# A change to a kernel

A Trainium2 kernel in Tile for eight cores. Each change is traced through the code before it is run; then its result is given, and at the end why.

## The inputs

From the reference program:

~~~python
kernel_name = 'mk_seq_preln_d2_jaxref_r8_324883'
~~~

The reference program's inputs, by name, type and shape, before any split over the cores:

~~~text
L0_attn_x: bfloat16 [2, 1024, 256]
L0_attn_W_attn: bfloat16 [256, 768]
L0_attn_W_proj: bfloat16 [256, 256]
L0_attn_lambda_q1: bfloat16 [256]
L0_attn_lambda_k1: bfloat16 [256]
L0_attn_lambda_q2: bfloat16 [256]
L0_attn_lambda_k2: bfloat16 [256]
L0_ffn_W_syn: bfloat16 [1024, 256]
L0_ffn_b_syn: bfloat16 [1024]
L0_ffn_W_out: bfloat16 [256, 1024]
L0_ffn_b_out: bfloat16 [256]
L0_ffn_gamma: bfloat16 [256]
L0_ffn_beta: bfloat16 [256]
L1_attn_Wq: bfloat16 [256, 2048]
L1_attn_Wk: bfloat16 [256, 2048]
L1_attn_Wv: bfloat16 [256, 2048]
L1_attn_Wo: bfloat16 [2048, 256]
L1_attn_bo: bfloat16 [256]
L1_ffn_w1: bfloat16 [256, 256]
L1_ffn_w3: bfloat16 [256, 256]
L1_ffn_w2: bfloat16 [256, 256]
L1_ffn_wr: bfloat16 [8, 256]
~~~

## The kernel

This version passes the check below. Parts that the changes do not touch are left out, as marked.

~~~python
import ml_dtypes
import numpy as np
import concourse.bass as bass
import concourse.tile as tile
from concourse import mybir
BF = mybir.dt.bfloat16
F32 = mybir.dt.float32
ALU = mybir.AluOpType
ACT = mybir.ActivationFunctionType
AX = mybir.AxisListType
LAM_INIT = 0.2
EPS = 1e-5
AIM = 93.5
GAIN3 = 0.6
ZAIM = 1.33
DENS = 1024 * 0.1647
GROUP = [list(range(8))]
def input_shard_spec():
    return {"L0_attn_x": ("core_a", None, None)}
def _consts():
    ident = np.eye(128, dtype=np.float32)
    sel = np.zeros((2, 2, 2, 128, 128), np.float32)
    for p in range(2):
        for a in range(2):
            for g in range(2):
                for d in range(8):
                    qr = g * 64 + (2 * p + a) * 8 + d
                    kr = 32 + qr
                    e = 64 * a + g * 8 + d
                    sel[0, p, 0, qr, e] = 1
                    sel[0, p, 1, qr, e + 16] = 1
                    sel[0, p, 0, qr, e + 48] = 1
                    sel[1, p, 0, kr, e] = 1
                    sel[1, p, 0, kr, e + 16] = 1
                    sel[1, p, 1, kr, e + 48] = 1
    mats = [ident] + [sel[q, p, l] for q in range(2) for p in range(2) for l in range(2)]
    bfc = np.concatenate(mats, axis=1).astype(ml_dtypes.bfloat16)
    sc = 8 ** -0.5
# ... lines 39 to 49 left out
    for r in (32, 33, 96, 97):
        f[r, 2] = 1.0
    f[:, 3:131] = ident
    f[:, 131:148] = np.arange(17)
    bm = np.zeros((8, 128, 2), np.float32)
# ... lines 55 to 57 left out
def kernel(tc, ins, outs):
# ... lines 59 to 66 left out
    PE, V, S, G = nc.tensor, nc.vector, nc.scalar, nc.gpsimd
    pid_v = nc.vector.partition_id()
    b4_v = nc.vector.snap((pid_v // 4) * 4)
    with tc.sbuf_pool(name="sb", bufs=1) as sb, tc.sbuf_pool(name="wk", bufs=2) as wk, \
            tc.psum_pool(name="ps", bufs=2) as ps:
        def ps_s(dt=F32, w=1024):
            return ps.tile([128, w], dt, name="s", tag="s", bufs=2)
        def ps_t(dt=F32, w=512):
            return ps.tile([128, w], dt, name="t", tag="t", bufs=3)
        def ps_o(dt=F32, w=512):
            return ps.tile([128, w], dt, name="o", tag="o", bufs=1)
        def ps_m(dt=F32, w=512):
            return ps.tile([128, w], dt, name="m", tag="t", bufs=3)
        ET = mybir.EngineType
# ... lines 81 to 83 left out
        xb = sb.tile([128, 8, 256], BF, name="xb", tag="J4")
        idb = sb.tile([128, 128], BF, name="idb")
# ... lines 86 to 90 left out
        cb = sb.tile([128, bfc_np.shape[1]], BF, name="cb")
        fc = sb.tile([128, fc_np.shape[1]], F32, name="fc")
        lamv = sb.tile([128, 4, 2], BF, name="lamv")
# ... lines 94 to 98 left out
        wst = sb.tile([128, 2, 192], BF, name="wst")
# ... lines 100 to 107 left out
        wsw = sb.tile([128, 4096], BF, name="wsw", tag="W8")
        wsyn = wsw[:, 0:2048].rearrange("p (t d) -> p t d", t=8)
        wout = wsw[:, 2048:4096].rearrange("p (t d) -> p t d", t=2)
        nc.sync.dma_start(out=wsyn, in_=ins["L0_ffn_W_syn"].rearrange("(t p) d -> p t d", p=128))
        nc.sync.dma_start(out=wout, in_=ins["L0_ffn_W_out"].rearrange("(t p) d -> p t d", p=128))
        bm = sb.tile([128, 2], F32, name="bm")
        nc.sync.dma_start(out=bm[:], in_=bm_d[bass.ds(pid_s, 1)].rearrange("o p c -> (o p) c"))
        xo = sb.tile([128, 2, 256], BF, name="xo")
        nc.sync.dma_start(out=xo[:], in_=x[0, bass.ds(j_s * 256, 256), :].rearrange("(t p) e -> p t e", p=128))
        wpj = sb.tile([128, 2, 256], BF, name="wpj")
        nc.sync.dma_start(out=wpj[:], in_=ins["L0_attn_W_proj"].rearrange("(k p) n -> p k n", p=128))
        bs8 = sb.tile([128, 8], BF, name="bs8")
        nc.sync.dma_start(out=bs8[:], in_=ins["L0_ffn_b_syn"].rearrange("(p c) -> p c", c=8))
        bsr = sb.tile([64, 1024], BF, name="bsr")
# ... lines 122 to 124 left out
        w132 = sb.tile([128, 3, 2, 256], BF, name="w132")
        for i, n in enumerate(("w1", "w3", "w2")):
            nc.sync.dma_start(out=w132[:, i], in_=ins["L1_ffn_" + n].rearrange("(t p) d -> p t d", p=128))
        wr = sb.tile([8, 256], BF, name="wr")
        nc.sync.dma_start(out=wr[:], in_=ins["L1_ffn_wr"][:])
        vecs = sb.tile([128, 4, 256], BF, name="vecs")
        for i, n in enumerate(("L0_ffn_b_out", "L0_ffn_gamma", "L0_ffn_beta", "L1_attn_bo")):
            nc.sync.dma_start(out=vecs[:, i, :], in_=ins[n][:].partition_broadcast(128))
        wqkv = sb.tile([128, 3, 2, 2048], BF, name="wqkv")
        for i, n in enumerate(("Wk", "Wv", "Wq")):
            nc.sync.dma_start(out=wqkv[:, i], in_=ins["L1_attn_" + n].rearrange("(k p) n -> p k n", p=128))
        hsel = sb.tile([64, 2048], BF, name="hsel")
        nc.sync.dma_start(out=hsel[:], in_=hs_d[:])
        wo = sb.tile([128, 16, 256], BF, name="wo")
        nc.sync.dma_start(out=wo[:], in_=ins["L1_attn_Wo"].rearrange("(k p) n -> p k n", p=128))
        ident = idb[:]
        def sel(q, p, l):
            o = 128 * (1 + q * 4 + p * 2 + l)
            return cb[:, o:o + 128]
        identf = fc[:, 3:131]
        onesm = sb.tile([128, 128], BF, name="onesm")
        V.memset(onesm[:], 1.0 / 256)
        onesf = sb.tile([128, 128], F32, name="onesf")
        V.memset(onesf[:], 1.0)
        epst = sb.tile([128, 1], F32, name="epst")
        V.memset(epst[:], EPS)
        onesb5 = onesm[:].unsqueeze(1).to_broadcast([128, 4, 128])
        def busy(n):
            wp = ps_t()
            for i in range(n):
                PE.matmul(wp[:].rearrange("p (a b) -> p a b", a=4), onesm[:], onesb5, start=True, stop=True)
        busy(6)
        zt, qbz = [], []
        for i in range(2):
            z_ = sb.tile([128, 2, 2, 64], BF, name=f"ztile{i}")
            G.memset(z_[:], 0.0)
            zt.append(z_)
            b_ = sb.tile([128, 2, 128], BF, name=f"qbz{i}")
            qbz.append(b_)
        kvbd = sb.tile([128, 16, 128], BF, name="kvbd")
        ksb = sb.tile([128, 512], BF, name="ksb")
        onesb = sb.tile([128, 1], BF, name="onesb")
        G.memset(onesb[:], 1.0)
        vaug = sb.tile([128, 8, 4, 17], BF, name="vaug")
        G.memset(vaug[:, :, :, 16:17], 1.0)
        xT = sb.tile([128, 2, 1024], BF, name="xT", tag="E4")
        st = sb.tile([128, 8, 6], F32, name="st")
        mv = sb.tile([128, 8, 2], F32, name="mv")
        r8 = sb.tile([128, 8], F32, name="r8")
        mps = ps_o()
        wc = sb.tile([128, 2, 192], F32, name="wc")
        whi = sb.tile([128, 2, 192], BF, name="whi")
        wlo = sb.tile([128, 2, 192], BF, name="wlo")
        tps = []
        for hf in range(2):
            tp = ps_t(BF, 1024)
            tps.append(tp)
            for t in range(4):
                for k in range(2):
                    PE.transpose(tp[:, (k * 4 + t) * 128:(k * 4 + t + 1) * 128],
                                 xb[:, 4 * hf + t, k * 128:(k + 1) * 128], ident)
        for k in range(2):
            PE.matmul(mps[:, 0:192], onesm[:], wst[:, k, :], start=k == 0, stop=k == 1)
        def stats(t):
            V.bn_stats(st[:, t, :], xb[:, t, :])
        def r_half(h):
            S.activation(r8[:, 4 * h:4 * h + 4], mv[:, 4 * h:4 * h + 4, 1], ACT.Ln, bias=epst[:])
            S.activation(r8[:, 4 * h:4 * h + 4], r8[:, 4 * h:4 * h + 4], ACT.Exp, scale=-0.5)
        def xT_half(h):
            S.copy(xT[:, :, h * 512:(h + 1) * 512], tps[h][:].rearrange("p (k q) -> p k q", k=2))
        lp = wk.tile([128, 2, 2], F32, name="lp")
        G.tensor_tensor(lp[:], lamv[:, 0:4:2, :], lamv[:, 1:4:2, :], ALU.mult)
        lr = wk.tile([128, 2], F32, name="lr")
        G.tensor_tensor(lr[:], lp[:, :, 0], lp[:, :, 1], ALU.add)
        lps = ps_t()
        PE.matmul(lps[:, 0:2], onesf[:], lr[:], start=True, stop=True)
        le = wk.tile([128, 2], F32, name="le")
        lam = wk.tile([128, 1], F32, name="lam")
        svec = sb.tile([128, 1], F32, name="svec")
        rbp = [ps_t() for h in range(2)]
        qk = [ps_s() for h in range(2)]
        def qk_mm(h):
            for n, (w, k) in enumerate(((whi, 0), (whi, 1), (wlo, 0), (wlo, 1))):
                PE.matmul(qk[h][:, 0:512], w[:, k, 0:128], xT[:, k, h * 512:(h + 1) * 512],
                          start=n == 0, stop=n == 3)
        def rb_mm(h):
            for t in range(4):
                PE.matmul(rbp[h][:, t * 128:(t + 1) * 128], r8[:, 4 * h + t:4 * h + t + 1].to_broadcast([128, 128]),
                          identf, start=True, stop=True)
        for t in range(4):
            stats(t)
# ... lines 216 to 220 left out
        G.tensor_tensor(lam[:], le[:, 0:1], le[:, 1:2], ALU.subtract)
        G.tensor_scalar(lam[:], lam[:], LAM_INIT, None, ALU.add)
        G.tensor_tensor(svec[:], fc[:, 1:2], lam[:], ALU.mult)
        G.tensor_tensor(svec[:], svec[:], fc[:, 0:1], ALU.add)
# ... lines 225 to 230 left out
        stats(6)
        stats(7)
        for t in range(4, 8):
            V.bn_aggr(mv[:, t, :], st[:, t, :])
        rb_mm(0)
        qk_mm(0)
        rb = sb.tile([128, 1024], F32, name="rb", tag="B4")
        qkf = sb.tile([128, 1024], F32, name="qkf", tag="C4")
        qhi = sb.tile([128, 1024], BF, name="qhi", tag="Q2a")
        qlo = sb.tile([128, 1024], BF, name="qlo", tag="Q2b")
        def hs(h):
            return slice(h * 512, (h + 1) * 512)
        xT_half(1)
        S.activation(rb[:, hs(0)], rbp[0][:], ACT.Copy, scale=svec[:])
        V.tensor_tensor(qkf[:, hs(0)], qk[0][:, 0:512], rb[:, hs(0)], ALU.mult)
        r_half(1)
        S.copy(qhi[:, hs(0)], qkf[:, hs(0)])
        V.tensor_tensor(qlo[:, hs(0)], qkf[:, hs(0)], qhi[:, hs(0)], ALU.subtract)
        rb_mm(1)
        qk_mm(1)
        S.activation(rb[:, hs(1)], rbp[1][:], ACT.Copy, scale=svec[:])
        qa = [sb.tile([128, 1024], BF, name=f"qa{p}") for p in range(2)]
        ka = [sb.tile([128, 1024], BF, name=f"ka{p}") for p in range(2)]
        def expand(which, p, h, eng):
            dst = (qa, ka)[which][p]
            hs = slice(h * 512, (h + 1) * 512)
            e = ps_t()
            PE.matmul(e[:], sel(which, p, 0), qhi[:, hs], start=True, stop=False)
            PE.matmul(e[:], sel(which, p, 1), qlo[:, hs], start=False, stop=True)
            if eng is V:
                V.tensor_scalar(dst[:, hs], e[:], fc[:, 2:3] if which == 1 else 0.0, None, ALU.add)
            elif which == 1:
                S.activation(dst[:, hs], e[:], ACT.Identity, bias=fc[:, 2:3])
            else:
                S.copy(dst[:, hs], e[:])
        def v_proj():
            vps = ps_t()
            for t in range(8):
                for k in range(2):
                    PE.matmul(vps[:, t * 64:(t + 1) * 64], xT[:, k, t * 128:(t + 1) * 128], whi[:, k, 128:192],
                              start=k == 0, stop=k == 1)
            V.tensor_tensor(vaug[:, :, :, 0:16], vps[:].rearrange("p (t h d) -> p t h d", t=8, h=4),
                            r8[:].unsqueeze(2).unsqueeze(3).to_broadcast([128, 8, 4, 16]), ALU.mult)
        absum = sb.tile([128, 2], F32, name="absum")
        junk = sb.tile([128, 2048], BF, name="junk", tag="J4")
        sca = sb.tile([128, 2], F32, name="sca")
        thr = sb.tile([128, 2], F32, name="thr")
        nthr = sb.tile([128, 2], F32, name="nthr")
        tern = sb.tile([128, 4096], BF, name="tern", tag="T8")
        tsyn = tern[:, 0:2048]
        tout = tern[:, 2048:4096]
        ta = sb.tile([128, 2048], BF, name="ta", tag="D4")
        tb = sb.tile([128, 2048], BF, name="tb", tag="C4")
        def scales_a():
            S.activation(junk[:], wsw[:, 0:2048], ACT.Abs, accum_out=absum[:, 0:1])
            S.activation(junk[:], wsw[:, 2048:4096], ACT.Abs, accum_out=absum[:, 1:2])
        def scales_b():
            aps = ps_o()
            PE.matmul(aps[:, 0:2], onesf[:], absum[:], start=True, stop=True)
            asb = wk.tile([128, 2], F32, name="asb")
            S.copy(asb[:], aps[:, 0:2])
            G.tensor_scalar(sca[:], asb[:], 1.0 / (1024 * 256), None, ALU.mult)
            G.tensor_scalar(thr[:], sca[:], 1e-8, 0.5, ALU.add, ALU.mult)
            G.tensor_scalar(nthr[:], thr[:], -1.0, None, ALU.mult)
            G.tensor_scalar(rs1[:], sca[:, 0:1], 1e-30, None, ALU.max)
        def ternary(c, lo, hi, eng):
            sl = slice(c * 2048 + lo, c * 2048 + hi)
            eng.tensor_scalar(ta[:, lo:hi], wsw[:, sl], thr[:, c:c + 1], None, ALU.is_gt)
            eng.tensor_scalar(tb[:, lo:hi], wsw[:, sl], nthr[:, c:c + 1], None, ALU.is_lt)
            eng.tensor_tensor(tern[:, sl], ta[:, lo:hi], tb[:, lo:hi], ALU.subtract)
        tsT = sb.tile([128, 2, 1024], BF, name="tsT", tag="E4")
        toT = sb.tile([128, 8, 256], BF, name="toT")
        def tern_T(c, q, tp):
            for i in range(4 * q, 4 * q + 4):
                if c == 0:
                    k, t = i // 8, i % 8
                    src = tsyn[:, t * 256 + k * 128:t * 256 + (k + 1) * 128]
                else:
                    n, t = i // 2, i % 2
                    src = tout[:, t * 1024 + n * 128:t * 1024 + (n + 1) * 128]
                o = (i * 128) % tp.shape[1]
                PE.transpose(tp[:, o:o + 128], src, ident)
        fst = sb.tile([128, 3], F32, name="fst")
        jk8 = sb.tile([128, 8], F32, name="jk8")
        bsc = sb.tile([64, 1024], F32, name="bsc", tag="B4")
        bhl = sb.tile([64, 1024], BF, name="bhl")
        ones1 = sb.tile([64, 128], BF, name="ones1")
        rs1 = sb.tile([128, 1], F32, name="rs1")
        t0 = sb.tile([128, 1], F32, name="t0")
        sig = sb.tile([128, 1], F32, name="sig0")
        base0 = sb.tile([128, 1], F32, name="base0")
        astep = sb.tile([128, 2], F32, name="astep")
        dstep3 = sb.tile([128, 1], F32, name="dstep3")
        dstep = sb.tile([128, 1], F32, name="dstep")
        def stats_a():
            V.reciprocal(rs1[:], rs1[:])
            G.memset(ones1[:], 1.0)
            V.tensor_scalar(jk8[:], bs8[:], rs1[:], 0.0, ALU.mult, ALU.add, accum_out=fst[:, 1:2])
            V.scalar_tensor_tensor(jk8[:], jk8[:], 1.0, jk8[:], ALU.mult, ALU.mult, accum_out=fst[:, 2:3])
        def bias_ops():
            hv = (slice(0, 512), slice(512, 1024))
            for h in hv:
                yield lambda: G.tensor_scalar(bsc[:, h], bsr[:, h], rs1[0:64, :], None, ALU.mult)
            yield lambda: G.tensor_copy(bhl[:], bsc[:])
            for h in hv:
                yield lambda: G.tensor_tensor(bhl[32:33, h], bsc[32:33, h], bhl[32:33, h], ALU.subtract)
        def stats_b(sp):
            f3 = sb.tile([128, 3], F32, name="f3")
            V.tensor_scalar(f3[:], sp[:, 0:3], 1.0 / 1024, None, ALU.mult)
            nv = sb.tile([128, 1], F32, name="nv")
            V.scalar_tensor_tensor(nv[:], f3[:, 1:2], f3[:, 1:2], f3[:, 2:3], ALU.mult, ALU.subtract)
            V.tensor_tensor(nv[:], f3[:, 0:1], nv[:], ALU.subtract)
            V.tensor_scalar(nv[:], nv[:], 1e-20, None, ALU.max)
            S.activation(sig[:], nv[:], ACT.Ln)
            S.activation(sig[:], sig[:], ACT.Exp, scale=0.5)
            return f3
        def stats_c(f3):
            V.scalar_tensor_tensor(t0[:], sig[:], ZAIM, f3[:, 1:2], ALU.mult, ALU.add)
            V.scalar_tensor_tensor(base0[:], sig[:], ZAIM - AIM / DENS, f3[:, 1:2], ALU.mult, ALU.add)
            V.tensor_scalar(dstep[:], sig[:], 1.0 / DENS, None, ALU.mult)
            V.tensor_scalar(dstep3[:], sig[:], GAIN3 / DENS, None, ALU.mult)
            V.tensor_scalar(astep[:, 0:1], sig[:], AIM / DENS, None, ALU.mult)
            V.tensor_scalar(astep[:, 1:2], sig[:], GAIN3 * AIM / DENS, None, ALU.mult)
        send = sb.tile([128, 8, 128], BF, name="send")
        recv = sb.tile([128, 8, 128], BF, name="recv")
        mxs, ops, pts = {}, {}, {}
        def s_tile(n):
            u, p, h = n // 4, (n // 2) % 2, n % 2
            if u == 0:
                p, h = h, p
            if n % 4 == 0:
                mxs[u] = wk.tile([128, 2, 2, 2], F32, name="mx", tag="mx", bufs=3)
            tl = ps_s()
            for a in range(2):
                PE.matmul(tl[:, a * 512:(a + 1) * 512], qa[p][64 * a:64 * a + 64, u * 128:(u + 1) * 128],
                          ka[p][64 * a:64 * a + 64, h * 512:(h + 1) * 512], start=True, stop=True)
            V.tensor_reduce(mxs[u][:, p, :, h], tl[:].rearrange("p (a k) -> p a k", a=2), AX.X, ALU.max, negate=True)
        def z_ops(u, pp_=slice(0, 2)):
            z_ = zt[u % 2]
            mx = mxs[u]
            mm = wk.tile([128, 2, 2], F32, name="mm", tag="mm")
            V.tensor_tensor(mm[:, pp_], mx[:, pp_, :, 0], mx[:, pp_, :, 1], ALU.min)
            G.tensor_copy(z_[:, pp_, :, 32], mm[:, pp_])
            G.tensor_tensor(z_[:, pp_, :, 33], mm[:, pp_], z_[:, pp_, :, 32], ALU.subtract)
        def z_mm(u, ps_=(0, 1)):
            z_ = zt[u % 2]
            us = slice(u * 128, (u + 1) * 128)
            m = ps_m()
            for p in ps_:
                ms = slice(p * 128, (p + 1) * 128)
                PE.matmul(m[:, ms], sel(0, p, 0), qhi[:, us], start=True, stop=False)
                PE.matmul(m[:, ms], sel(0, p, 1), qlo[:, us], start=False, stop=False)
                PE.matmul(m[:, ms], z_[:, p].rearrange("p a c -> p (a c)"), ident, start=False, stop=True)
            n = len(ps_)
            S.copy(qbz[u % 2][:, ps_[0]:ps_[0] + n, :],
                   m[:, ps_[0] * 128:(ps_[0] + n) * 128].rearrange("p (b q) -> p b q", b=n))
        def st_pair(i):
            u, p, c = i // 8, (i // 4) % 2, (i // 2) % 2
            tl = [ps_t(), ps_t()]
            for kk in range(4):
                kt = 4 * c + kk
                for a in range(2):
                    r_ = slice(64 * a, 64 * a + 64)
                    PE.matmul(tl[a][:, kk * 128:(kk + 1) * 128], ka[p][r_, kt * 128:(kt + 1) * 128],
                              qbz[u % 2][r_, p, :], start=True, stop=True)
            for a in range(2):
                pt = wk.tile([128, 512], BF, name="pt", tag="pt", bufs=4)
                S.activation(pt[:], tl[a][:], ACT.Exp)
                pts[i + a] = pt
        def pv(i):
            u, p, c, a = i // 8, (i // 4) % 2, (i // 2) % 2, i % 2
            h = 2 * p + a
            if i % 8 == 0:
                ops[u] = ps_o()
            for kk in range(4):
                PE.matmul(ops[u][:, h * 17:(h + 1) * 17], pts[i][:, kk * 128:(kk + 1) * 128],
                          vaug[:, 4 * c + kk, h, :], start=(i % 8 == 0 and kk == 0),
                          stop=(i % 8 == 7 and kk == 3), skip_group_check=True)
        osbs = {}
        def finish_a(u):
            osbs[u] = wk.tile([128, 4, 17], F32, name="osb", tag="osb")
            S.copy(osbs[u][:].rearrange("p h d -> p (h d)"), ops[u][:, 0:68])
        def finish_b(u):
            osb = osbs[u]
            rcm = wk.tile([128, 2, 4], F32, name="rcm")
            rc = wk.tile([128, 4], F32, name="rc")
            V.reciprocal(rc[:], osb[:, :, 16])
            G.tensor_tensor(rcm[:], bm[:].unsqueeze(2).to_broadcast([128, 2, 4]),
                            rc[:].unsqueeze(1).to_broadcast([128, 2, 4]), ALU.mult)
            s, c = u // 2, (u % 2) * 64
            for b in range(2):
                G.tensor_tensor(send[:, 4 * b + s, c:c + 64].rearrange("p (h d) -> p h d", h=4), osb[:, :, 0:16],
                                rcm[:, b, :].unsqueeze(2).to_broadcast([128, 4, 16]), ALU.mult)
        fin = []
        V.tensor_tensor(qkf[:, hs(1)], qk[1][:, 0:512], rb[:, hs(1)], ALU.mult)
        expand(0, 0, 0, S)
        V.tensor_copy(qhi[:, hs(1)], qkf[:, hs(1)])
        expand(1, 0, 0, V)
        V.tensor_tensor(qlo[:, hs(1)], qkf[:, hs(1)], qhi[:, hs(1)], ALU.subtract)
        expand(0, 1, 0, S)
        expand(1, 1, 0, S)
        bops = bias_ops()
        zp = None
        for n in range(32 + 7):
            if n < 32:
                s_tile(n)
                if n == 29:
                    z_ops(7, slice(0, 1))
                elif n == 31:
                    z_ops(7, slice(1, 2))
                elif n % 4 == 3:
                    z_ops(n // 4)
            if n == 1:
                expand(1, 0, 1, S)
                expand(1, 1, 1, S)
            if n == 2:
                scales_a()
            if n == 3:
                v_proj()
            if n == 4:
                expand(0, 0, 1, S)
                expand(0, 1, 1, S)
            for u in fin:
                finish_b(u)
            fin = []
            if n == 32:
                z_mm(7, (0,))
            if n == 33:
                z_mm(7, (1,))
            g = n - 6
            if 0 <= g < 32:
                st_pair(2 * g)
            if 1 <= g < 33:
                for i in (2 * g - 2, 2 * g - 1):
                    pv(i)
                    if i % 8 == 7:
                        finish_a(i // 8)
                        fin.append(i // 8)
            if n % 4 == 1 and 5 <= n < 33:
                z_mm((n - 5) // 4)
            if n == 5:
                scales_b()
            if n == 7:
                stats_a()
            if n in (8, 9, 12, 13, 16):
                next(bops)()
            if n in (17, 20, 24):
                k = (17, 20, 24).index(n)
                ternary(0, k * 256, k * 256 + 256, G)
            if n == 28:
                G.memset(ksb[:], 0.0)
            if n == 32:
                ternary(0, 768, 2048, V)
                ternary(1, 0, 2048, V)
                tsp = ps_s(BF, 2048)
                zp = [ps_s()]
            if 34 <= n < 38:
                tern_T(0, n - 34, tsp)
        V.tensor_copy(tsT[:].rearrange("p a b -> p (a b)"), tsp[:])
        for u in fin:
            finish_b(u)
        S.activation(junk[:], tsyn, ACT.Abs, accum_out=fst[:, 0:1])
        zp.append(ps_s())
        def bias_mm(t):
            for h in range(2):
                PE.matmul(zp[t][:, h * 512:(h + 1) * 512], ones1[:], bhl[:, h * 512:(h + 1) * 512],
                          start=True, stop=False, skip_group_check=True)
        bias_mm(0)
        toTf = toT[:].rearrange("p a b -> p (a b)")
        for h in range(2):
            tp = ps_t(BF, 1024)
            for q in range(2):
                tern_T(1, 2 * h + q, tp)
            V.tensor_copy(toTf[:, h * 1024:(h + 1) * 1024], tp[:])
        bias_mm(1)
        with tc.collective(replica_groups=GROUP, shared_outs=[recv[:]], sems=1) as cc:
            (rs,) = cc.sems
            inc = cc.remote_dma_broadcast_einops(recv[:], send[:], remote_sem=rs, rearrange="R P S F -> S P R F")
            cc.wait_inc(rs, inc, acquire=[recv[:]])
        G.memset(kvbd[:], 0.0)
        def rstd(r, var):
            S.activation(r, var, ACT.Ln, bias=epst[:])
            S.activation(r, r, ACT.Exp, scale=-0.5)
        def transp(dst, src, eng=None):
            tp = ps_t(BF, 1024)
            for k in range(2):
                for t in range(2):
                    PE.transpose(tp[:, (k * 2 + t) * 128:(k * 2 + t + 1) * 128], src[:, t, k * 128:(k + 1) * 128],
                                 ident)
            (eng or V.tensor_copy)(dst[:].rearrange("p a b -> p (a b)"), tp[:, 0:512])
        attT = sb.tile([128, 2, 256], BF, name="attT")
        x1 = sb.tile([128, 2, 256], F32, name="x1")
        xf = sb.tile([128, 2, 256], F32, name="xf")
        xfb = sb.tile([128, 2, 256], BF, name="xfb")
        xfT = sb.tile([128, 2, 256], BF, name="xfT")
        s6 = sb.tile([128, 2, 6], F32, name="s6")
        m2 = sb.tile([128, 2, 2], F32, name="m2")
        r2 = sb.tile([128, 2], F32, name="r2")
        sp = ps_o()
        PE.matmul(sp[:, 0:3], onesf[:], fst[:], start=True, stop=True)
        f3 = stats_b(sp)
        att = sb.tile([128, 2, 256], BF, name="att")
        for t in range(2):
# ... lines 534 to 536 left out
            for k in range(2):
                PE.transpose(tp[:, k * 128:(k + 1) * 128], att[:, t, k * 128:(k + 1) * 128], ident)
            (V.tensor_copy if t == 1 else S.copy)(attT[:, :, t * 128:(t + 1) * 128],
                                                  tp[:, 0:256].rearrange("p (k q) -> p k q", k=2))
        for t in range(2):
# ... lines 542 to 549 left out
        for t in range(2):
            V.tensor_scalar(xfb[:, t, :], x1[:, t, :], m2[:, t, 0:1], r2[:, t:t + 1], ALU.subtract, ALU.mult)
            tp = ps_t(BF, 1024)
            for k in range(2):
                PE.transpose(tp[:, k * 128:(k + 1) * 128], xfb[:, t, k * 128:(k + 1) * 128], ident)
            (V.tensor_copy if t == 1 else S.copy)(xfT[:, :, t * 128:(t + 1) * 128],
                                                  tp[:, 0:256].rearrange("p (k q) -> p k q", k=2))
        for t in range(2):
            G.tensor_scalar(xf[:, t, :], x1[:, t, :], m2[:, t, 0:1], r2[:, t:t + 1], ALU.subtract, ALU.mult)
        G.tensor_tensor(xf[:], xf[:], vecs[:, 0, :].unsqueeze(1).to_broadcast([128, 2, 256]), ALU.add)
        stats_c(f3)
        for t in range(2):
            for h in range(2):
                for k in range(2):
                    PE.matmul(zp[t][:, h * 512:(h + 1) * 512], xfT[:, k, t * 128:(t + 1) * 128],
                              tsT[:, k, h * 512:(h + 1) * 512], start=False, stop=k == 1, skip_group_check=True)
        zs = sb.tile([128, 2, 1024], F32, name="zs", tag="Q8")
        jv = sb.tile([128, 1024], BF, name="jv", tag="Q2a")
        js = sb.tile([128, 1024], BF, name="js", tag="Q2b")
        zm = sb.tile([128, 2, 1024], F32, name="zm", tag="A8")
        cand = sb.tile([128, 2, 72], F32, name="cand")
        m17 = sb.tile([128, 2, 17], F32, name="m17")
        cn = sb.tile([128, 2, 4], F32, name="cn")
        tt = sb.tile([128, 2, 3], F32, name="tt")
        ntt = sb.tile([128, 2, 3], F32, name="ntt")
        dd = sb.tile([128, 2, 3], F32, name="dd")
        thz = sb.tile([128, 2], F32, name="thz")
        zb = sb.tile([128, 2, 1024], BF, name="zb", tag="D4")
        for t in range(2):
            S.copy(zb[:, t, :], zp[t][:])
        for t in range(2):
            S.copy(zs[:, t, :], zp[t][:])
        def count(t, n, thr_):
            V.tensor_scalar(jv[:], zb[:, t, :], thr_, None, ALU.is_ge, ALU.add, accum_out=cn[:, t, n:n + 1])
        def step(t, n):
            base = base0[:] if n == 0 else dd[:, t, n - 1:n]
            V.tensor_scalar(tt[:, t, n:n + 1], cn[:, t, n:n + 1], dstep3[:] if n == 2 else dstep[:], base,
                            ALU.mult, ALU.add)
            if n < 2:
                V.tensor_scalar(dd[:, t, n:n + 1], tt[:, t, n:n + 1], astep[:, n:n + 1], None, ALU.subtract)
        hid = sb.tile([128, 2, 1024], BF, name="hid", tag="B4")
        hT = sb.tile([128, 8, 256], BF, name="hT", tag="C4")
        def segmax(t, g):
            V.max(cand[:, t, g * 8:(g + 1) * 8], zm[:, t, g * 128:(g + 1) * 128])
        def mask(t):
            if t == 1:
                G.tensor_tensor(zm[:, t, :], js[:], zs[:, t, :], ALU.mult)
                return
            V.scalar_tensor_tensor(zm[:, t, :], zs[:, t, :], tt[:, t, 2:3], zs[:, t, :], ALU.is_lt, ALU.mult)
        def exact(t):
            S.activation(js[:], zp[t][:], ACT.Sign, bias=tt[:, t, 2:3], scale=-1.0, accum_out=cn[:, t, 3:4])
        def pick_ops(t):
            yield lambda: V.max(m17[:, t, 1:9], cand[:, t, 0:64])
            yield lambda: V.tensor_scalar(dd[:, t, 2:3], cn[:, t, 3:4], 0.5, 102.0 - 512.0, ALU.mult, ALU.add)
            yield lambda: V.match_replace(zm[:, t, 0:64], m17[:, t, 1:9], cand[:, t, 0:64], 0.0)
            yield lambda: V.max(m17[:, t, 9:17], zm[:, t, 0:64])
            yield lambda: V.scalar_tensor_tensor(cand[:, t, 0:17], fc[:, 131:148], dd[:, t, 2:3], m17[:, t, :],
                                                 ALU.is_equal, ALU.mult, accum_out=thz[:, t:t + 1])
            yield lambda: V.tensor_scalar(thz[:, t:t + 1], thz[:, t:t + 1], 0.0, None, ALU.max)
        yps = {}
        def hid_T(t):
            yps[t] = ps_o() if t == 0 else ps_m()
            for h in range(2):
                tp = ps_s(BF, 2048)
                for n in range(4):
                    c = (4 * h + n) * 128
                    PE.transpose(tp[:, n * 128:(n + 1) * 128], hid[:, t, c:c + 128], ident)
                S.copy(hT[:, 4 * h:4 * h + 4, t * 128:(t + 1) * 128],
                       tp[:, 0:512].rearrange("p (n q) -> p n q", n=4))
            for n in range(8):
                PE.matmul(yps[t][:, 0:256], hT[:, n, t * 128:(t + 1) * 128], toT[:, n, :], start=n == 0, stop=n == 7)
        def make_hid(t):
            V.scalar_tensor_tensor(hid[:, t, :], zs[:, t, :], thz[:, t:t + 1], zs[:, t, :], ALU.is_ge, ALU.mult)
        x2 = sb.tile([128, 2, 256], F32, name="x2")
        hb = sb.tile([128, 2, 256], BF, name="hb")
        sc2 = sb.tile([128, 1], F32, name="sc2")
        G.tensor_tensor(sc2[:], sca[:, 0:1], sca[:, 1:2], ALU.mult)
        G.tensor_tensor(x1[:], x1[:], vecs[:, 2, :].unsqueeze(1).to_broadcast([128, 2, 256]), ALU.add)
        ys = [wk.tile([128, 256], F32, name="y", tag="y") for t in range(2)]
        def ln_stats(t, src):
            V.bn_stats(s6[:, t, :], src)
            V.bn_aggr(m2[:, t, :], s6[:, t, :])
            rstd(r2[:, t:t + 1], m2[:, t, 1:2])
        def y_a(t):
            V.scalar_tensor_tensor(ys[t][:], yps[t][:, 0:256], sc2[:], xf[:, t, :], ALU.mult, ALU.add)
            ln_stats(t, ys[t][:])
            V.scalar_tensor_tensor(ys[t][:], ys[t][:], m2[:, t, 0:1], vecs[:, 1, :], ALU.subtract, ALU.mult)
        def y_b(t):
            V.scalar_tensor_tensor(x2[:, t, :], ys[t][:], r2[:, t:t + 1], x1[:, t, :], ALU.mult, ALU.add)
            ln_stats(t, x2[:, t, :])
        def y_c(t):
            V.tensor_scalar(hb[:, t, :], x2[:, t, :], m2[:, t, 0:1], r2[:, t:t + 1], ALU.subtract, ALU.mult)
        def cnt(t, n):
            count(t, n, t0[:] if n == 0 else tt[:, t, n - 1:n])
# ... lines 644 to 681 left out
        hbT = sb.tile([128, 2, 256], BF, name="hbT")
        transp(hbT, hb)
        man.__exit__(None, None, None)
        kn = sb.tile([128, 2, 2048], BF, name="kn", tag="T8")
        vn = sb.tile([128, 2, 2048], BF, name="vn", tag="W8")
        qT = sb.tile([128, 16, 256], BF, name="qT", tag="Q8")
        def proj(i, t, c, eng):
            pp = ps_s()
            for h in range(2):
                cs = c * 1024 + h * 512
                for k in range(2):
                    PE.matmul(pp[:, h * 512:(h + 1) * 512], hbT[:, k, t * 128:(t + 1) * 128],
                              wqkv[:, i, k, cs:cs + 512], start=k == 0, stop=k == 1)
            dst = (kn, vn)[i][:, t, c * 1024:(c + 1) * 1024]
            if eng is V:
                (V.tensor_scalar(dst, pp[:], 0.0, None, ALU.max) if i == 0 else V.tensor_copy(dst, pp[:]))
            else:
                S.activation(dst, pp[:], ACT.Relu if i == 0 else ACT.Copy)
        def qproj(g, eng):
            pp = ps_s()
            for i in range(4):
                f = g * 4 + i
                for k in range(2):
                    PE.matmul(pp[:, i * 256:(i + 1) * 256], wqkv[:, 2, k, f * 128:(f + 1) * 128], hbT[:, k, :],
                              start=k == 0, stop=k == 1)
            dst = qT[:, g * 4:(g + 1) * 4, :].rearrange("p a b -> p (a b)")
            if eng is V:
                V.tensor_scalar(dst, pp[:], 0.0, None, ALU.max)
            else:
                S.activation(dst, pp[:], ACT.Relu)
        kvs = sb.tile([128, 16, 64], BF, name="kvs")
        kva = [sb.tile([128, 8, 512], BF, name=f"kva{c}", tag=f"ex{c}") for c in range(2)]
        ksall = sb.tile([128, 8, 16], F32, name="ksall")
        def gather(dst, src):
            with tc.collective(replica_groups=GROUP, shared_outs=[dst], sems=1) as cc:
                (rs,) = cc.sems
                inc = cc.remote_dma_broadcast_einops(dst, src, remote_sem=rs, repeat="R p f -> S p R f")
                cc.wait_inc(rs, inc, acquire=[dst])
        def kv_half(c):
            pp = ps_s()
            for i in range(8):
                hp = c * 8 + i
                for t in range(2):
                    PE.matmul(pp[:, i * 128:(i + 1) * 128], kn[:, t, hp * 128:(hp + 1) * 128],
                              vn[:, t, hp * 128:(hp + 1) * 128], start=t == 0, stop=t == 1)
            pv_ = pp[:].rearrange("p (a b e) -> p a b e", a=8, b=2)
            V.tensor_copy(kvs[0:64, c * 8:c * 8 + 8, :], pv_[0:64, :, 0, :])
            S.copy(kvs[64:128, c * 8:c * 8 + 8, :], pv_[64:128, :, 1, :])
            gather(kva[c][:], kvs[:, c * 8:c * 8 + 8, :].rearrange("p a e -> p (a e)"))
        man = tc.manual_schedule(engines={ET.PE, ET.Activation, ET.DVE})
# ... lines 732 to 735 left out
        proj(0, 1, 1, S)
        ksp = ps_m()
        proj(1, 0, 0, V)
        for hp in range(16):
            for t in range(2):
                PE.matmul(ksp[:, hp:hp + 1], kn[:, t, hp * 128:(hp + 1) * 128], onesb[:, 0:1],
                          start=t == 0, stop=t == 1)
        kss = sb.tile([128, 16], F32, name="kss")
# ... lines 744 to 753 left out
        ksum = sb.tile([128, 16], F32, name="ksum")
# ... lines 755 to 758 left out
        def ksum_half(c):
            k01 = sb.tile([128, 2, 512], BF, name=f"k01{c}")
            V.tensor_tensor(k01[:], kva[c][:, bass.ds(b4_v, 2), :], kva[c][:, bass.ds(b4_v + 2, 2), :], ALU.add)
            k01v = k01[:].rearrange("p r (a e) -> p r a e", a=8)
            for hf in range(2):
                prt = slice(64 * hf, 64 * hf + 64)
                V.tensor_tensor(kvbd[prt, c * 8:c * 8 + 8, 64 * hf:64 * hf + 64], k01v[prt, 0], k01v[prt, 1], ALU.add)
        ksum_half(0)
        dn = ps_o()
        for t in range(2):
            for hp in range(16):
                PE.matmul(dn[:, t * 32:(t + 1) * 32], qT[:, hp, t * 128:(t + 1) * 128], ksb[:, hp * 32:(hp + 1) * 32],
                          start=hp == 0, stop=hp == 15)
        rd = sb.tile([128, 2, 32], F32, name="rd")
        rdb = sb.tile([128, 2, 2, 32], BF, name="rdb")
        V.tensor_scalar(rd[:].rearrange("p t h -> p (t h)"), dn[:, 0:64], 1e-6, None, ALU.max)
        V.reciprocal(rd[:], rd[:])
        V.tensor_copy(rdb[:, :, 0, :], rd[:])
        V.tensor_tensor(rdb[:, :, 1, :], rd[:], rdb[:, :, 0, :], ALU.subtract)
        w132T = sb.tile([128, 3, 2, 256], BF, name="w132T")
        for i in range(3):
            tp = ps_t(BF, 1024)
            for k in range(2):
                for t in range(2):
                    PE.transpose(tp[:, (k * 2 + t) * 128:(k * 2 + t + 1) * 128],
                                 w132[:, i, t, k * 128:(k + 1) * 128], ident)
            S.activation(w132T[:, i].rearrange("p a b -> p (a b)"), tp[:, 0:512], ACT.Copy,
                         scale=1.0 if i == 0 else 0.5)
        wrT = sb.tile([128, 2, 8], BF, name="wrT")
        tp = ps_t(BF, 1024)
        for k in range(2):
            PE.transpose(tp[:, k * 8:(k + 1) * 8], wr[:, k * 128:(k + 1) * 128], ident[0:8, 0:8])
        S.copy(wrT[:].rearrange("p a b -> p (a b)"), tp[:, 0:16])
        rtp = ps_t(BF, 1024)
        for t in range(2):
            PE.transpose(rtp[0:64, t * 128:(t + 1) * 128], rdb[:, t].rearrange("p a h -> p (a h)"), ident)
        rdT = sb.tile([64, 256], BF, name="rdT")
        V.tensor_copy(rdT[:], rtp[0:64, 0:256])
        oT = sb.tile([128, 16, 256], BF, name="oT", tag="W8")
        bcs = sb.tile([128, 2, 1024], F32, name="bcs", tag="A8")
        wops = [ps_o(), ps_m()]
        def wo_mm(g):
            for n in range(g * 4, g * 4 + 4):
                for t in range(2):
                    PE.matmul(wops[t][:, 0:256], oT[:, n, t * 128:(t + 1) * 128], wo[:, n, :],
                              start=n == 0, stop=n == 15)
        def out_mm(g):
            pp = ps_s()
            for i in range(4):
                hp = g * 4 + i
                PE.matmul(pp[:, i * 256:(i + 1) * 256], kvbd[:, hp, :], qT[:, hp, :], start=True, stop=True)
            return pp
        def bc_mm(g):
            for h in range(2):
                bp = ps_t()
                for i in range(2):
                    hp = g * 4 + 2 * h + i
                    PE.matmul(bp[:, i * 256:(i + 1) * 256], hsel[:, hp * 128:(hp + 1) * 128], rdT[:],
                              start=True, stop=True)
                S.copy(bcs[:, g % 2, h * 512:(h + 1) * 512], bp[:])
        outp = {}
        def norm(g):
            V.tensor_tensor(oT[:, g * 4:(g + 1) * 4, :].rearrange("p a b -> p (a b)"), outp[g][:],
                            bcs[:, g % 2, :], ALU.mult)
# ... lines 823 to 838 left out
        wo_mm(3)
        man.__exit__(None, None, None)
        x3 = sb.tile([128, 2, 256], F32, name="x3")
        x3b = sb.tile([128, 2, 256], BF, name="x3b")
        h3 = sb.tile([128, 2, 256], BF, name="h3")
        for t in range(2):
            pp = wops[t]
            G.tensor_tensor(x2[:, t, :], x2[:, t, :], vecs[:, 3, :], ALU.add)
            V.tensor_tensor(x3[:, t, :], pp[:, 0:256], x2[:, t, :], ALU.add)
            S.copy(x3b[:, t, :], x3[:, t, :])
            V.bn_stats(s6[:, t, :], x3[:, t, :])
            V.bn_aggr(m2[:, t, :], s6[:, t, :])
            rstd(r2[:, t:t + 1], m2[:, t, 1:2])
            V.tensor_scalar(h3[:, t, :], x3[:, t, :], m2[:, t, 0:1], r2[:, t:t + 1], ALU.subtract, ALU.mult)
        xall = sb.tile([128, 8, 512], BF, name="xall", tag="ex0")
# ... lines 854 to 864 left out
        h3T = sb.tile([128, 2, 256], BF, name="h3T")
        transp(h3T, h3)
        def silu2(dst, src, w):
            e = wk.tile([128, w], F32, name="sig", tag="sig")
            S.activation(e[:], src, ACT.Tanh, scale=0.5)
            V.scalar_tensor_tensor(dst, e[:], 1.0, src, ALU.add, ALU.mult)
        h1T = sb.tile([128, 2, 256], BF, name="h1T")
# ... lines 872 to 876 left out
        silu2(h1T[:].rearrange("p a b -> p (a b)"), pp[:], 512)
        lg = ps_m()
        gt = sb.tile([128, 2, 8], BF, name="gt")
        for t in range(2):
# ... lines 881 to 883 left out
        ls = wk.tile([128, 2, 8], F32, name="ls")
        V.tensor_copy(ls[:].rearrange("p a b -> p (a b)"), lg[:, 0:16])
        for t in range(2):
            m8 = wk.tile([128, 8], F32, name="m8")
            V.max(m8[:], ls[:, t, :])
            nm = wk.tile([128, 1], F32, name="nm")
            V.tensor_scalar(nm[:], m8[:, 0:1], -1.0, None, ALU.mult)
            ge = wk.tile([128, 8], F32, name="ge")
            S.activation(ge[:], ls[:, t, :], ACT.Exp, bias=nm[:])
            gs = wk.tile([128, 1], F32, name="gs")
            V.scalar_tensor_tensor(ge[:], ls[:, t, :], m8[:, 1:2], ge[:], ALU.is_ge, ALU.mult, accum_out=gs[:])
            V.reciprocal(gs[:], gs[:])
            V.tensor_scalar(gt[:, t, :], ge[:], gs[:], None, ALU.mult)
        h2 = sb.tile([128, 2, 256], BF, name="h2")
        pp = ps_t()
# ... lines 899 to 902 left out
        silu2(h2[:].rearrange("p a b -> p (a b)"), pp[:], 512)
        yp = ps_m()
        for i in range(2):
            for t in range(2):
                PE.matmul(yp[:, i * 8:(i + 1) * 8], h2[:, t, i * 128:(i + 1) * 128], gt[:, t, :],
                          start=t == 0, stop=t == 1)
        ysb = sb.tile([128, 16], F32, name="ysb")
        V.tensor_copy(ysb[:], yp[:, 0:16])
        yall = sb.tile([128, 8, 16], F32, name="yall")
# ... lines 912 to 915 left out
        yt = sb.tile([128, 16], F32, name="yt")
        V.tensor_reduce(yt[:], yall[:].rearrange("p r f -> p f r"), AX.X, ALU.add)
        ytb = sb.tile([128, 16], BF, name="ytb")
        V.tensor_copy(ytb[:], yt[:])
        fp = ps_o()
        for k in range(2):
            PE.matmul(fp[0:8, 0:256], ytb[:, k * 8:(k + 1) * 8], w132T[:, 2, k, :], start=k == 0, stop=k == 1)
        fo = sb.tile([8, 256], BF, name="fo")
# ... lines 924 to 926 left out
~~~

## The check

Each version is built for the chip and then run in the instruction-level simulator with its race detector on. The run must end, and the outputs must be finite and agree with the reference within bounds. A version can fail by a data race, a semaphore race, a deadlock, NaN or inf, wrong values, a read of memory that it has not written, or a refusal by the build. The simulator fills memory that was never written with NaN and refuses most reads of bytes that still belong to an earlier tile. Tile gives a tile its slot at its first write; tiles of one tag take their slots in the order in which the code first writes them, while other ready work may be reordered; a deadlock over slots is found when the kernel is built. The race detector takes semaphore waits and drains, with what follows from them, as order. Queue order serves between TensorE's matmuls and transposes, except in the row-tile case below; on another engine it does not order a compute instruction's write after an earlier compute instruction's read, whatever the distance. It also counts as data races, when nothing orders them, two engines on one PSUM bank and 32-partition quadrant, reads included; two matmuls from different row tiles of one tiling mode into one bank and quadrant; and two Pool instructions in which different Q7 cores both read or both write the same 16 partitions, the cores being counted from each operand's start partition. A wait on an engine's compute instruction covers its earlier compute instructions. Most reads of SBUF or PSUM bytes last written under another tensor's name are refused, padding included.

## Change 1, to the kernel above

~~~diff
--- before.py
+++ after.py
@@ -5,6 +5,7 @@
 from concourse import mybir
 BF = mybir.dt.bfloat16
 F32 = mybir.dt.float32
+U16 = mybir.dt.uint16
 ALU = mybir.AluOpType
 ACT = mybir.ActivationFunctionType
 AX = mybir.AxisListType
@@ -245,7 +246,10 @@
         V.tensor_tensor(qkf[:, hs(0)], qk[0][:, 0:512], rb[:, hs(0)], ALU.mult)
         r_half(1)
         S.copy(qhi[:, hs(0)], qkf[:, hs(0)])
+        absw = sb.tile([128, 4096], BF, name="absw", tag="A8")
+        V.tensor_scalar(absw[:, 0:2048].bitcast(U16), wsw[:, 0:2048].bitcast(U16), 0x7FFF, None, ALU.bitwise_and)
         V.tensor_tensor(qlo[:, hs(0)], qkf[:, hs(0)], qhi[:, hs(0)], ALU.subtract)
+        V.tensor_scalar(absw[:, 2048:4096].bitcast(U16), wsw[:, 2048:4096].bitcast(U16), 0x7FFF, None, ALU.bitwise_and)
         rb_mm(1)
         qk_mm(1)
         S.activation(rb[:, hs(1)], rbp[1][:], ACT.Copy, scale=svec[:])
@@ -281,15 +285,14 @@
         tout = tern[:, 2048:4096]
         ta = sb.tile([128, 2048], BF, name="ta", tag="D4")
         tb = sb.tile([128, 2048], BF, name="tb", tag="C4")
-        def scales_a():
-            S.activation(junk[:], wsw[:, 0:2048], ACT.Abs, accum_out=absum[:, 0:1])
-            S.activation(junk[:], wsw[:, 2048:4096], ACT.Abs, accum_out=absum[:, 1:2])
-        def scales_b():
-            aps = ps_o()
-            PE.matmul(aps[:, 0:2], onesf[:], absum[:], start=True, stop=True)
-            asb = wk.tile([128, 2], F32, name="asb")
-            S.copy(asb[:], aps[:, 0:2])
-            G.tensor_scalar(sca[:], asb[:], 1.0 / (1024 * 256), None, ALU.mult)
+        def scales_mm(c, aps):
+            for i in range(8):
+                o = c * 2048 + i * 256
+                PE.matmul(aps[:, c * 256:(c + 1) * 256], onesm[:], absw[:, o:o + 256], start=i == 0, stop=i == 7)
+        def scales(aps):
+            for c in range(2):
+                S.activation(junk[:, 0:256], aps[:, c * 256:(c + 1) * 256], ACT.Copy, accum_out=absum[:, c:c + 1])
+            G.tensor_scalar(sca[:], absum[:], 1.0 / 1024, None, ALU.mult)
             G.tensor_scalar(thr[:], sca[:], 1e-8, 0.5, ALU.add, ALU.mult)
             G.tensor_scalar(nthr[:], thr[:], -1.0, None, ALU.mult)
             G.tensor_scalar(rs1[:], sca[:, 0:1], 1e-30, None, ALU.max)
@@ -337,6 +340,7 @@
         def stats_b(sp):
             f3 = sb.tile([128, 3], F32, name="f3")
             V.tensor_scalar(f3[:], sp[:, 0:3], 1.0 / 1024, None, ALU.mult)
+            V.tensor_scalar(f3[:, 0:1], f3[:, 0:1], 2.0, None, ALU.mult)
             nv = sb.tile([128, 1], F32, name="nv")
             V.scalar_tensor_tensor(nv[:], f3[:, 1:2], f3[:, 1:2], f3[:, 2:3], ALU.mult, ALU.subtract)
             V.tensor_tensor(nv[:], f3[:, 0:1], nv[:], ALU.subtract)
@@ -365,25 +369,22 @@
                 PE.matmul(tl[:, a * 512:(a + 1) * 512], qa[p][64 * a:64 * a + 64, u * 128:(u + 1) * 128],
                           ka[p][64 * a:64 * a + 64, h * 512:(h + 1) * 512], start=True, stop=True)
             V.tensor_reduce(mxs[u][:, p, :, h], tl[:].rearrange("p (a k) -> p a k", a=2), AX.X, ALU.max, negate=True)
-        def z_ops(u, pp_=slice(0, 2)):
+        def z_ops(i):
+            u, pp_ = i // 2, slice(i % 2, i % 2 + 1)
             z_ = zt[u % 2]
             mx = mxs[u]
             mm = wk.tile([128, 2, 2], F32, name="mm", tag="mm")
             V.tensor_tensor(mm[:, pp_], mx[:, pp_, :, 0], mx[:, pp_, :, 1], ALU.min)
             G.tensor_copy(z_[:, pp_, :, 32], mm[:, pp_])
             G.tensor_tensor(z_[:, pp_, :, 33], mm[:, pp_], z_[:, pp_, :, 32], ALU.subtract)
-        def z_mm(u, ps_=(0, 1)):
-            z_ = zt[u % 2]
+        def z_mm(i):
+            u, p = i // 2, i % 2
             us = slice(u * 128, (u + 1) * 128)
             m = ps_m()
-            for p in ps_:
-                ms = slice(p * 128, (p + 1) * 128)
-                PE.matmul(m[:, ms], sel(0, p, 0), qhi[:, us], start=True, stop=False)
-                PE.matmul(m[:, ms], sel(0, p, 1), qlo[:, us], start=False, stop=False)
-                PE.matmul(m[:, ms], z_[:, p].rearrange("p a c -> p (a c)"), ident, start=False, stop=True)
-            n = len(ps_)
-            S.copy(qbz[u % 2][:, ps_[0]:ps_[0] + n, :],
-                   m[:, ps_[0] * 128:(ps_[0] + n) * 128].rearrange("p (b q) -> p b q", b=n))
+            PE.matmul(m[:, 0:128], sel(0, p, 0), qhi[:, us], start=True, stop=False)
+            PE.matmul(m[:, 0:128], sel(0, p, 1), qlo[:, us], start=False, stop=False)
+            PE.matmul(m[:, 0:128], zt[u % 2][:, p].rearrange("p a c -> p (a c)"), ident, start=False, stop=True)
+            S.copy(qbz[u % 2][:, p, :], m[:, 0:128])
         def st_pair(i):
             u, p, c = i // 8, (i // 4) % 2, (i // 2) % 2
             tl = [ps_t(), ps_t()]
@@ -430,34 +431,31 @@
         expand(0, 1, 0, S)
         expand(1, 1, 0, S)
         bops = bias_ops()
-        zp = None
-        for n in range(32 + 7):
+        for n in range(32 + 5):
             if n < 32:
                 s_tile(n)
-                if n == 29:
-                    z_ops(7, slice(0, 1))
-                elif n == 31:
-                    z_ops(7, slice(1, 2))
-                elif n % 4 == 3:
-                    z_ops(n // 4)
+                if n == 2:
+                    z_ops(0)
+                elif n % 2 == 1:
+                    z_ops(n // 2)
             if n == 1:
                 expand(1, 0, 1, S)
                 expand(1, 1, 1, S)
             if n == 2:
-                scales_a()
+                aps = ps_o()
+                scales_mm(0, aps)
+                v_proj()
             if n == 3:
-                v_proj()
-            if n == 4:
+                scales_mm(1, aps)
                 expand(0, 0, 1, S)
                 expand(0, 1, 1, S)
+                scales(aps)
             for u in fin:
                 finish_b(u)
             fin = []
-            if n == 32:
-                z_mm(7, (0,))
-            if n == 33:
-                z_mm(7, (1,))
-            g = n - 6
+            if n % 2 == 1 and 3 <= n < 35:
+                z_mm((n - 3) // 2)
+            g = n - 4
             if 0 <= g < 32:
                 st_pair(2 * g)
             if 1 <= g < 33:
@@ -466,30 +464,27 @@
                     if i % 8 == 7:
                         finish_a(i // 8)
                         fin.append(i // 8)
-            if n % 4 == 1 and 5 <= n < 33:
-                z_mm((n - 5) // 4)
-            if n == 5:
-                scales_b()
             if n == 7:
                 stats_a()
-            if n in (8, 9, 12, 13, 16):
+            if 6 <= n < 16 and n % 2 == 0:
                 next(bops)()
-            if n in (17, 20, 24):
-                k = (17, 20, 24).index(n)
-                ternary(0, k * 256, k * 256 + 256, G)
-            if n == 28:
+            if 16 <= n < 31 and n % 2 == 0:
+                k = (n - 16) // 2
+                ternary(0, k * 128, k * 128 + 128, G)
+            if n == 4:
                 G.memset(ksb[:], 0.0)
             if n == 32:
-                ternary(0, 768, 2048, V)
+                ternary(0, 1024, 2048, V)
+                tsp = ps_s(BF, 2048)
                 ternary(1, 0, 2048, V)
-                tsp = ps_s(BF, 2048)
                 zp = [ps_s()]
-            if 34 <= n < 38:
-                tern_T(0, n - 34, tsp)
+            if n >= 35:
+                tern_T(0, 2 * (n - 35), tsp)
+                tern_T(0, 2 * (n - 35) + 1, tsp)
         V.tensor_copy(tsT[:].rearrange("p a b -> p (a b)"), tsp[:])
         for u in fin:
             finish_b(u)
-        S.activation(junk[:], tsyn, ACT.Abs, accum_out=fst[:, 0:1])
+        S.activation(junk[:, 0:1024], tsyn[:, 0:1024], ACT.Abs, accum_out=fst[:, 0:1])
         zp.append(ps_s())
         def bias_mm(t):
             for h in range(2):
~~~

### Trace

1. The diff, in order.
- `U16` alias.
- New tile `absw` [128,4096] BF, 8 KiB, tag A8, filled by two V `bitwise_and` instructions.
- `scales_a`/`scales_b` become `scales_mm` (PE into one `ps_o` bank) and `scales` (two S activations, then G).
- `stats_b` doubles `f3[:, 0:1]`.
- `z_ops` and `z_mm` take a half index i (u = i // 2, p = i % 2).
- The loop runs 37 trips with new positions for `z_ops`, scales, `v_proj`, `expand`, `z_mm`, `st_pair`, `bops`, `ternary`, `ksb` and `tern_T`.
- The final Abs covers 1024 columns.

2. `absw`: are the operands legal and written first? `wsw` is filled by the two DMAs into `wsyn` and `wout`, which are views of the same tile. Both operands of the mask are 2-byte in SBUF. The Trainium skill's vector state page says that AND is exact on raw bits and that a uint16 stream is zero-extended, so 0x7FFF clears the bf16 sign. Both halves are written before `scales_mm` reads them under that name. Later A8 tiles are `zm` and `bcs`, also 8 KiB, first written long afterwards. Any A8 use in left-out lines is not visible.

3. `scales_mm`: does the second group spoil the first? `aps[:, 0:256]` and `aps[:, 256:512]` share one 2 KiB bank. The calls at n = 2 and n = 3 run group 0 to `i == 7` before group 1 starts. The Trainium skill's PSUM page says that a starting matmul clears the bits and not the data, so group 0's finished sums stay. Arithmetic: 1/256 times the sum over partitions and 8 chunks, summed over 256 columns, gives total/256; then 1/1024 gives total/(1024·256), the old scale. Closed by `1.0 / 1024`.

4. Tag o has one buffer. `aps` is written at n = 2 and read by `scales` at n = 3. `ops[0]` is first written by `pv(0)` when g = n - 4 = 1, so n = 5. The slot can be released by S before then.

5. `junk` (tag J4) is now first written at n = 3; the printed readers of `xb`, the statistics and transposes, come earlier. `absum` gets both columns before G reads it.

6. `z_ops` schedule, first trips. The selector is `if n == 2: z_ops(0)` and `elif n % 2 == 1: z_ops(n // 2)`.
- n = 0: nothing.
- n = 1: the first test is false, the second true, and 1 // 2 = 0, so `z_ops(0)` is called.
- n = 2: `z_ops(0)` again.
- n = 3: `z_ops(1)`.
Middle, n = 17: `z_ops(8)`. Last, n = 31: `z_ops(15)`.

7. Are the bytes present at n = 1? `s_tile` swaps for u = 0: `p, h = h, p`.
- n = 0 writes mx[:, 0, :, 0].
- n = 1: (p, h) = (0, 1) becomes (1, 0), so mx[:, 1, :, 0].
- n = 2: (1, 0) becomes (0, 1), so mx[:, 0, :, 1].
- n = 3 writes mx[:, 1, :, 1].
`z_ops(0)` uses slice(0, 1) and runs `V.tensor_tensor(mm[:, pp_], mx[:, pp_, :, 0], mx[:, pp_, :, 1], ALU.min)`. At n = 1 its second input is mx[:, 0, :, 1], written only by `s_tile(2)`.

8. Could those bytes hold something else of that tile? `mxs[0]` is created at n = 0 as the first printed `mx` tile, and its only printed writer is the `tensor_reduce`. Nothing clears it. Tile cannot order this read behind a writer that comes later in the code; it would order the later write after the read instead. So V reads two unwritten columns per partition on every schedule.

9. Does the repeat at n = 2 erase the effect? It rewrites z_[:, 0, :, 32] and column 33 with good values before `z_mm(0)` at n = 3, so the attention result may recover. The read itself has already happened, and the check lists a read of unwritten memory as a failure.

10. `z_mm` positions: at n = 2i + 3, i = 0 falls at n = 3 and i = 15 at n = 33. `st_pair(0)` is at n = 4 and `st_pair(4)`, the first with p = 1, at n = 6, after `z_mm(1)` at n = 5. The last `st_pair(62)` is at n = 35 and the last `pv` at n = 36, the final trip. This holds.

11. `bops` positions: `6 <= n < 16 and n % 2 == 0` gives 6, 8, 10, 12, 14, five calls for five yields. `stats_a()` stays at n = 7 and holds `V.reciprocal(rs1[:], rs1[:])`. At n = 6 the first G operation, `bsr[:, h] * rs1`, therefore uses the value left by `scales`, max(sca, 1e-30), not its reciprocal. Formerly the first call was at n = 8. Columns 0:512 of the bias are scaled by s instead of 1/s: wrong numbers unless those biases are zero, which the printed lines do not show. Tile keeps program order here, so it is not a race.

12. `ternary`: n = 16, 18, …, 30 gives k = 0..7, columns 0:1024 on G; V does 1024:2048 at n = 32. Together they cover 2048. `tern_T`: n = 35 does q = 0, 1 and n = 36 does q = 2, 3, all 16 blocks of `tsp`. Tag s first writes run `tsp`, `zp[0]`, `zp[1]`; the last waits for the `tsT` copy, which comes before it.

13. The halved Abs reads 1024 written columns, and `f3[:, 0:1]` is doubled. It estimates a variance from half of the ternary rows, 131,072 entries, for a starting threshold that `step` refines. A small sampling error, not a decisive one.

14. Ranking: the n = 1 read of mx[:, 0, :, 1] is certain on every schedule and precedes the n = 6 bias fault, which would show only as wrong values at the end. The NaN fill could surface as a NaN report, but its origin is the unwritten read. The forecast is failure by that read.

Verdict before the run: it reads memory that it has not written, or goes out of bounds (chance of passing: 4 in 100).

### Result

The version read memory that it had not written, or went out of bounds.

~~~text
concourse.bass_interp.WorkerFailure: Worker process crashed during simulation: 1 (exit code 1), 2 (exit code 1), 3 (exit code 1), 4 (exit code 1), 5 (exit code 1), 6 (exit code 1), 7 (exit code 1), 8 (exit code 1)
Worker 1 raised RuntimeError: Attempt to read data for sbuf tensor mx_336 (id: 80) accessed memory that's uninitialized
(The other workers' errors are in this exception's `raised`, and on stderr.)
~~~

## Trying a fix

Steps 6 to 8 found this fault: the uninitialized read of `mx_336` fits the `z_ops(0)` call at n = 1, ahead of `s_tile(2)`. The `elif` needs a lower bound. Step 11's early bias call at n = 6 is mended too, by restoring the start at n = 8.

~~~diff
--- before.py
+++ after.py
@@ -437,5 +437,5 @@
                 if n == 2:
                     z_ops(0)
-                elif n % 2 == 1:
+                elif n % 2 == 1 and n > 2:
                     z_ops(n // 2)
             if n == 1:
@@ -467,5 +467,5 @@
             if n == 7:
                 stats_a()
-            if 6 <= n < 16 and n % 2 == 0:
+            if 8 <= n < 17 and n % 2 == 0:
                 next(bops)()
             if 16 <= n < 31 and n % 2 == 0:
~~~

`z_ops` then runs once per half: index 0 at n = 2, indices 1 to 15 at n = 3 to 31, each after both `s_tile` writes and before its `z_mm`. The bias calls fall at 8, 10, 12, 14 and 16, still five, all after `stats_a`. No tile or buffer is added. The remaining risk is the accuracy of the halved Abs estimate, which the early stop hid. Chance of passing: 85 in 100.

The patched version passed the check.

The patched version passes the whole check, values included, so it is free of the unwritten read. The patch cures it by dropping the premature call, and adds no wait or tile. The bias hunk follows from the code but was not tested alone, so no run proves its need. It moves the five bias calls two trips later, the last to n = 16 beside the first `ternary`. Nothing was run on a chip.

## Why change 1 failed

The deciding rule is the check's own: unwritten memory may as a rule not be read, and Tile orders a read only behind writers that come earlier in the code. Before the change, `z_ops` ran at n % 4 == 3, after all four `s_tile` calls of its u, with the two halves of u = 7 at n = 29 and n = 31, so the swapped order of u = 0 did not matter.

The bias fault has another rule: an operand updated in place gives whichever value program order puts before the reader. The first bias call stood at n = 8, behind `V.reciprocal(rs1[:], rs1[:])` at n = 7.

On a chip (not run) the early call would likely leave no trace: the n = 2 call rewrites z_[:, 0, :, 32] and z_[:, 0, :, 33] before `z_mm(0)` reads them at n = 3. So this read by itself appears to trouble only the checker; the version's separate bias fault would not be excused by that.

The trace in hindsight. The forecast was right, and steps 6 to 8 decided it. Step 11's second fault follows from the code, but the failing run stopped before any outputs were compared, and the patched version mends both at once, so no run shows it alone. The failing run does not test step 13's view that half of the `tsyn` rows suffice for a starting threshold, but the patched version keeps those lines and passes, so it holds there. Step 13 names only the starting threshold, while `stats_c` also takes `base0`, `dstep`, `dstep3` and `astep` from the same `sig`, so the estimate sets the step sizes too.

To carry over. When a loop's trigger is moved to half units, list for each early trip which slice the consumer reads and which trip writes it, above all where the first unit has a swapped order and its own special case that a general branch can also match.
